# A change to a kernel

A Trainium2 kernel in Tile. Each change is traced through the code before it is run; then its result is given, and at the end why.

## The inputs

From the reference program:

~~~python
kernel_name = 'mk_xattn_seq_d1_seqx_r2_d3dc25'
_drawn_inputs = setup_inputs
def setup_inputs(seed: int=0):
    np.random.seed(seed)
    _w = jnp.asarray
    def _rec_inputs():
        import jax
        import jax.numpy as jnp
        _rk = jax.random.key(seed)
        x = -0.0003929 + 0.9999 * jax.random.normal(jax.random.fold_in(_rk, 1), (8, 512, 1024), jnp.float32)
        _lenS = 512 - jax.random.randint(jax.random.fold_in(_rk, 7), (8,), 0, max(1, 512 // 4) + 1, jnp.int32)
        _lenS2 = 512 - jax.random.randint(jax.random.fold_in(_rk, 8), (8,), 0, max(1, 512 // 4) + 1, jnp.int32)
        _ctx_2048P = jax.random.normal(jax.random.fold_in(_rk, 11), (8, 16, 1024), jnp.float32)
        _ctx_2048c = jax.random.dirichlet(jax.random.fold_in(_rk, 511), 0.3 * jnp.ones((16,), jnp.float32), (8, 512))
        _ctx_2048t = jnp.einsum('bsk,bkd->bsd', _ctx_2048c, _ctx_2048P)
        _ctx_2048t = _ctx_2048t * jax.lax.rsqrt(jnp.mean(jnp.square(_ctx_2048t)) + 1e-12) * 0.953939
        ctx_2048 = 2.81802e-05 + 1.00001 * (_ctx_2048t + 0.3 * jax.random.normal(jax.random.fold_in(_rk, 611), (8, 512, 1024), jnp.float32))
        return (x, ctx_2048)
    x, ctx_2048 = _rec_inputs()
    def _L0_xattn_setup():
        import jax, jax.numpy as jnp
        import numpy as np
        B, C1, C2, N = (8, 512, 512, 1024)
        D = C2 // 8
        key = jax.random.key(seed)
        ks = jax.random.split(key, 8)
        s1 = 1.0 / np.sqrt(C1)
        s2 = 1.0 / np.sqrt(C2)
        return {'x1': jax.random.normal(ks[0], (B, C1, N), jnp.float32), 'x2': jax.random.normal(ks[1], (B, C2, N), jnp.float32), 'Wq': jax.random.uniform(ks[2], (D, C1), jnp.float32, -s1, s1), 'bq': jax.random.uniform(ks[3], (D,), jnp.float32, -s1, s1), 'Wk': jax.random.uniform(ks[4], (D, C2), jnp.float32, -s2, s2), 'bk': jax.random.uniform(ks[5], (D,), jnp.float32, -s2, s2), 'Wv': jax.random.uniform(ks[6], (C1, C2), jnp.float32, -s2, s2), 'bv': jax.random.uniform(ks[7], (C1,), jnp.float32, -s2, s2)}
    _L0_xattn_all = _L0_xattn_setup()
    _L0_xattn_in = {k: v for k, v in _L0_xattn_all.items() if k in ('Wq', 'bq', 'Wk', 'bk', 'Wv', 'bv')}
    del _L0_xattn_all
    return {'x': x, 'ctx_2048': ctx_2048, 'L0_xattn_Wq': _L0_xattn_in['Wq'], 'L0_xattn_bq': _L0_xattn_in['bq'], 'L0_xattn_Wk': _L0_xattn_in['Wk'], 'L0_xattn_bk': _L0_xattn_in['bk'], 'L0_xattn_Wv': _L0_xattn_in['Wv'], 'L0_xattn_bv': _L0_xattn_in['bv']}
def setup_inputs(seed=0):
    import zlib
    import numpy as np
    out = dict(_drawn_inputs(seed))
    spreads = {}
    factors = {'L0_xattn_bq': 2.746, 'L0_xattn_bk': 8.0}
    for name, (base, spread) in spreads.items():
        noise = np.random.default_rng([zlib.crc32(name.encode()), seed]).standard_normal(out[name].shape)
        drawn = base * np.exp(spread * noise) if base else spread * noise
        out[name] = jnp.asarray(drawn.astype(out[name].dtype))
    for name, factor in factors.items():
        out[name] = (out[name] * factor).astype(out[name].dtype)
    return out
~~~

## The kernel

This version passes the check below. Parts that the changes do not touch are left out, as marked.

~~~python
from contextlib import ExitStack
import concourse.bass as bass
import concourse.tile as tile
from concourse import mybir
from concourse.bass import ts
from concourse.bass_isa import ReduceOp
from concourse._compat import with_exitstack
F32 = mybir.dt.float32
AF = mybir.ActivationFunctionType
ALU = mybir.AluOpType
@with_exitstack
def kernel_body(
# ... lines 13 to 22 left out
):
    nc = tc.nc
    P = 128
    B, C, N = x1.shape
# ... lines 27 to 29 left out
    MH = N // P // 2
    WARM = 7
    lo, hi = slice(0, D), slice(D, 2 * D)
    const = ctx.enter_context(tc.tile_pool(name="const", bufs=1))
    sb = ctx.enter_context(tc.tile_pool(name="sb", bufs=1))
# ... lines 35 to 40 left out
    ps_a = ctx.enter_context(
        tc.tile_pool(name="ps_a", bufs=1, space=bass.MemoryType.PSUM)
    )
# ... lines 44 to 47 left out
    w = {
        k: const.tile([P, 2, C // 2], F32, name=f"w_{k}")
        for k in ("11", "12", "21", "22", "S1", "S2", "S4")
# ... lines 51 to 55 left out
    def left_sums(a, *ks):
        for k in ks:
            if k == "S3":
                nc.vector.tensor_tensor(a["21"], a["11"], a["21"], ALU.subtract)
                a["S3"] = a["21"]
            elif k == "S4":
                nc.vector.tensor_tensor(a[k], a["12"], a["S2"], ALU.subtract)
            else:
                x, y = {"S1": ("21", "22"), "S2": ("11", "S1")}[k]
                nc.vector.tensor_tensor(a[k], a[x], a[y], ALU.subtract)
    def value_sums(*ks):
        for k in ks:
            out, x, y, op = {
                "S1": ("S1", "21", "22", ALU.add),
                "S2": ("S2", "S1", "11", ALU.subtract),
                "S3": ("21", "11", "21", ALU.subtract),
                "S4": ("S4", "12", "S2", ALU.subtract),
            }[k]
            nc.vector.tensor_tensor(w[out], w[x], w[y], op)
        w["S3"] = w["21"]
    class Batch:
        def __init__(self, b):
            self.b = b
            self.a, self.e, self.t, self.y, self.o = {}, {}, {}, {}, {}
            self.mx, self.top, self.den, self.few, self.rden, self.row = {}, {}, {}, {}, {}, {}
            self.tmp, self.bank = {}, {}
            self.inner = {}
            self.six = 2 <= b < B - 2
# ... lines 84 to 94 left out
    def sum_a(s, *ks):
        for k in ks:
            if k != "S3":
                s.a[k] = sb.tile([P, MH, C // 2], F32, tag=f"a{k}", name=f"a{k}_{s.b}")
        left_sums(s.a, *ks)
    def copied_s4(s):
        s.a["S4"] = sb.tile([P, MH, C // 2], F32, tag="aS4", name=f"aS4_{s.b}")
        nc.scalar.mul(s.a["S4"], s.a["S2"], -1.0)
    def add_s4(s):
        nc.gpsimd.dma_start(s.a["S4"], x2T[s.b, 0, 1], accum_op=ALU.add)
    def begin_s1(s):
        s.a["S1"] = sb.tile([P, MH, C // 2], F32, tag="aS1", name=f"aS1_{s.b}")
        nc.scalar.mul(s.a["S1"], s.a["22"], -1.0)
    def end_s1(s):
        nc.gpsimd.dma_start(s.a["S1"], x2T[s.b, 1, 0], accum_op=ALU.add)
    def negate(s, k):
        if k == "S2":
# ... lines 112 to 114 left out
        nc.scalar.mul(s.a[k], s.a["S1" if k == "S2" else "21"], -1.0)
# ... lines 116 to 132 left out
    def queries(s, bank=None):
        ps = project(s, "q", wq_sb, bank)
        s.q = sb.tile([P, N], F32, tag="q", name=f"q_{s.b}", bufs=2)
        def evict():
            halves = ((0, lo, hi), (1, hi, lo))
            for h, r, o in halves:
                nc.scalar.activation(
                    s.q[r, ts(h, H)], ps[r, :], AF.Identity, bias=bq_sb[r, :]
                )
            for h, r, o in halves:
                nc.sync.dma_start(s.q[o, ts(h, H)], s.q[r, ts(h, H)])
        return evict
# ... lines 145 to 176 left out
    def folds(s, h, kind, op, to=MH):
        for i in range(1, to):
            fold(s, h, i, kind, op)
            yield
# ... lines 181 to 183 left out
    def highest(s, h, halves=True):
        if halves:
            fold_halves(s, h, ALU.max)
        s.top[h] = sb.tile([P, H], F32, tag="top", name=f"top_{s.b}_{h}", bufs=2)
        nc.gpsimd.partition_all_reduce(s.top[h], s.mx[h][:, 0, :], P, ReduceOp.max)
# ... lines 189 to 202 left out
    def sum_1(s):
        t = s.t["T3"]
# ... lines 205 to 233 left out
    def first_exponentials(s, g, i):
        e = s.e[0][:, g, i, :]
        nc.vector.tensor_tensor(e, e, s.top[0], ALU.subtract)
        nc.scalar.activation(e, e, AF.Exp)
    def lower(s, h, i):
        e = s.e[h][:, :, i, :]
        top = s.top[h].unsqueeze(1).to_broadcast([P, 2, H])
        nc.vector.tensor_tensor(e, e, top, ALU.subtract)
    def lowers(s, h, of, to):
        for i in range(of, to):
            lower(s, h, i)
            yield
    def exponential(s, h, i):
        e = s.e[h][:, :, i, :]
        nc.scalar.activation(e, e, AF.Exp)
    def exponentials(s, h, i):
        lower(s, h, i)
        exponential(s, h, i)
    def right_sums(t, k):
        x, y, op = {
            "T1": ("12", "11", ALU.subtract),
            "T2": ("T1", "22", ALU.add),
            "T3": ("22", "12", ALU.add),
            "T2 of T3": ("T3", "11", ALU.subtract),
        }[k]
        nc.vector.tensor_tensor(t[k[:2]], t[x], t[y], op)
    def open_t(s):
        for n in ("T1", "T2"):
# ... lines 262 to 264 left out
        s.t["T3"] = s.t["12"]
    def copy_t4(s, parts=(0, 2)):
        if parts[0] == 0:
            s.t["T4"] = sb.tile([P, MH, H], F32, tag="eT4", name=f"eT4_{s.b}")
        t4 = s.t["T4"]
        for i in parts:
            nc.scalar.mul(t4[:, i : i + 2, :], s.t["21"][:, i : i + 2, :], -1.0)
    def add_t4(s):
        t4 = s.t["T4"]
        for i in (0, 2):
            nc.gpsimd.dma_start(t4[:, i : i + 2, :], s.t["T2"][:, i : i + 2, :], accum_op=ALU.add)
    def begin_t1(s):
        for i in (0, 2):
            nc.scalar.mul(s.t["T1"][:, i : i + 2, :], s.t["22"][:, i : i + 2, :], -1.0)
    def end_t1(s):
        for i in (0, 2):
            nc.gpsimd.dma_start(
                s.t["T1"][:, i : i + 2, :], s.t["T2"][:, i : i + 2, :], accum_op=ALU.add
            )
    def sum_t3(s, i):
        t3 = s.t["T3"][:, i : i + 2, :]
# ... lines 286 to 290 left out
    def copy_u1(s, j):
        if j == 0:
            s.tmp[1] = sb.tile([P, 2, H], F32, tag="y22" if s.six else "yT1", name=f"uy1_{s.b}")
# ... lines 294 to 301 left out
    def parts_6(s, k0):
        def part(j, k):
            nc.tensor.matmul(
                s.bank["a", j], s.a["S2"][:, k, ts(j, P)], s.t["T2"][:, k, :], start=False, stop=False, skip_group_check=True
# ... lines 306 to 328 left out
    def sum_y(s, k):
        y = s.y
        if k == "T2":
            for n in ("T1", "T2", "T4"):
                y[n] = sb.tile([P, 2, H], F32, tag=f"y{n}", name=f"y{n}_{s.b}")
            nc.vector.tensor_tensor(y["T2"], y["11"], y["T3"], ALU.add)
        else:
            nc.vector.tensor_tensor(y[k], y["22" if k == "T1" else "21"], y["T2"], ALU.subtract)
    def copy_yt4(s):
        nc.scalar.mul(s.y["T4"], s.y["T2"], -1.0)
    HALVES = left, right = slice(0, H // 2), slice(H // 2, H)
    MULT = {
        1: ("11", "11", "a", True),
        2: ("12", "21", "c", True),
        6: ("S2", "T2", "a", False),
        7: ("S3", "T3", "c", True),
        5: ("S1", "T1", "a", False),
        3: ("S4", "22", "a", False),
        4: ("22", "T4", "c", False),
    }
    def o_bank(s, bank):
        return {"a": "c", "c": "a"}[bank] if s.b == B - 1 else bank
    def multiply(s, stage, i, left, right, n_k, hook=None, rows=range(2)):
        ka, kb, bank, opens = MULT[i]
        if stage == "o":
            if i == 2:
                bank, opens = "c" if s.one else "p", False
            if bank != "p":
                bank = o_bank(s, bank)
        for j in rows:
            if opens:
                s.bank[bank, j] = ps_a.tile(
                    [P, H], F32, tag=f"{bank}{j}", name=f"ps_{stage}{bank}{j}_{s.b}_{i}"
                )
            ps = s.bank[bank, j]
            for k in range(n_k):
                nc.tensor.matmul(
                    ps,
                    left[ka][:, k, ts(j, P)],
                    right[kb][:, k, :],
                    start=opens and k == 0,
                    stop=i in (2, 3, 4) and k == n_k - 1,
                    skip_group_check=True,
                )
            if i in (1, 6, 5):
                if j == 0:
                    s.tmp[i] = sb.tile([P, 2, H], F32, tag=f"u{i}", name=f"u{stage}{i}_{s.b}")
                nc.scalar.copy(s.tmp[i][:, j, :], ps)
                if hook and j == 0:
                    hook()
    def multiply_o1(s):
        for j in range(2):
            s.bank["p", j] = ps = ps_s.tile([P, H], F32, tag="s", name=f"ps_o1{j}_{s.b}")
            for k in range(2):
                nc.tensor.matmul(
                    ps, w["11"][:, k, ts(j, P)], s.y["11"][:, k, :], start=k == 0, stop=False, skip_group_check=True
                )
            s.bank["a", j] = a = ps_a.tile([P, H], F32, tag=f"a{j}", name=f"ps_oa{j}_{s.b}_1")
# ... lines 387 to 394 stand in the diff
        streams = list(streams)
        while streams:
            for stream in list(streams):
                if next(stream, "end") == "end":
                    streams.remove(stream)
    def singly(*operations):
        for operation in operations:
            operation()
            yield
    def in_turn(*streams):
        for stream in streams:
# ... lines 406 to 413 stand in the diff
        v = {f"{p + 1}{q + 1}": x[:, ts(q, MH // 2), ts(p, P)] for p in range(2) for q in range(2)}
        sums = sb.tile([P, 4, MH // 2, P], F32, tag=tag, name=f"aI{i}_{s.b}")
        s.inner[i] = v
        for z, (k, x, y, op) in enumerate(LEFT_SUM if i in (1, 2) else LEFT):
            v[k] = sums[:, z]
            nc.vector.tensor_tensor(v[k], v[x], v[y], op)
            yield
    def inner_left(s, i, x, tag):
        weave(left_stream(s, i, x, tag))
    def right_stream(s, i, x, *tags):
        half = x.shape[1] // 2
        v = {f"{q + 1}{r + 1}": x[:, ts(q, half), ts(r, H // 2)] for q in range(2) for r in range(2)}
        last = 4 // len(tags)
        shape = [P, last, half, H // 2]
        sums = [sb.tile(shape, F32, tag=t, name=f"eI{i}{t}_{s.b}") for t in tags]
        if i in (1, 2):
            for z, k in enumerate(("T1", "T2", "T4", "T3")):
# ... lines 431 to 439 stand in the diff
                yield
            return
        both, t2, t4 = sums[0][:, 0:2], sums[-1][:, last - 2], sums[-1][:, last - 1]
        part = x.rearrange("p (q k) (r n) -> p q k r n", q=2, r=2)
        nc.vector.tensor_tensor(
            both, part[:, :, :, 1, :], part[:, 0].rearrange("p k r n -> p r k n"), ALU.subtract
        )
        s.inner[i, "t"] = v | {"T1": both[:, 0], "T3": both[:, 1], "T2": t2, "T4": t4}
        yield
        nc.vector.tensor_tensor(t2, both[:, 0], v["22"], ALU.subtract)
        yield
        nc.vector.tensor_tensor(t4, v["21"], t2, ALU.add)
        yield
    def inner_right(s, i, x, *tags):
        weave(right_stream(s, i, x, *tags))
    def inner_product(s, i, z, ps, opens, *copies):
        ka, kb, _, _ = MULT[z]
        n_k = s.inner[i][ka].shape[1]
        for k in range(n_k):
            nc.tensor.matmul(
                ps,
                s.inner[i][ka][:, k, :],
                s.inner[i, "t"][kb][:, k, :],
                start=opens and k == 0,
                stop=z in (2, 3, 4) and k == n_k - 1,
                skip_group_check=True,
            )
        for copy in copies:
            nc.scalar.copy(copy, ps)
    def inner_parts(s, i):
        ks = ("third", "chain") if i in ((1, 6, 7) if s.six else (2, 7)) else ("chain", "third")
        of = {k: ps_s.tile([P, H], F32, tag="s", name=f"ps_i{i}{k}_{s.b}")[:, left] for k in ks}
        return of["chain"], of["third"]
    def left_values(i, k):
        x = w[k]
        inner_w[i] = v = {f"{p + 1}{q + 1}": x[:, q : q + 1, ts(p, P)] for p in range(2) for q in range(2)}
        if i == "o3":
            sums = sb.tile([P, 4, 1, P], F32, tag="aS1", name=f"w_I{k}")
        else:
            sums = const.tile([P, 4, 1, P], F32, name=f"w_I{k}")
        for z, (k, x, y, op) in enumerate(LEFT):
            v[k] = sums[:, z]
            nc.vector.tensor_tensor(v[k], v[x], v[y], op)
            yield
    ORDER573 = (
        (5, 0), (5, 1), (7, 1), (7, 7), (5, 2), (3, 7), (3, 1), (7, 6), (7, 2), (3, 6), (5, 3), (7, 5), (7, 4),
        (3, 2), (7, 3), (3, 4), (3, 5), (4, 2), (4, 3), (3, 3), (4, 0), (4, 1), (4, 4), (4, 5),
    )
    def multiply_573(s):
        s.inner["o7"], s.inner["o3"] = inner_w["o7"], inner_w["o3"]
        a = [ps_a.tile([P, H], F32, tag=f"a{j}", name=f"ps_oa{j}_{s.b}_7") for j in range(2)]
        chain, third = inner_parts(s, "o7")
        d = [ps_s.tile([P, H], F32, tag="s", name=f"ps_od{j}_{s.b}_3") for j in range(2)]
        for j in range(2):
            s.bank["a", j], s.bank["d", j] = a[j], d[j]
        v = sb.tile([P, H], F32, tag="top", name=f"vo73_{s.b}", bufs=2)
# ... lines 496 to 518 left out
        for x in ORDER573:
            if x[0] == 5:
                j, k = divmod(x[1], 2)
                ps = s.bank["c", j]
                nc.tensor.matmul(
                    ps,
                    w["S1"][:, k, ts(j, P)],
                    s.y["T1"][:, k, :],
# ... lines 527 to 534 left out
            elif x[0] == 4:
                part, k = divmod(x[1], 2)
                if x[1] == 2:
                    s.bank["last"] = last = ps_a.tile([P, H], F32, tag="c0", name="ps_last")
# ... lines 539 to 542 left out
                nc.tensor.matmul(
                    ps[:, n],
                    w["22"][:, k, ts(j, P)],
                    s.y["T4"][:, k, n],
# ... lines 547 to 566 left out
    def multiply_57(s, hook):
        s.inner["o7"] = inner_w["o7"]
        on, fresh = o_bank(s, "a"), o_bank(s, "c")
        bank = [ps_a.tile([P, H], F32, tag=f"{fresh}{j}", name=f"ps_o{fresh}{j}_{s.b}_7") for j in range(2)]
        s.bank[fresh, 0], s.bank[fresh, 1] = b0, b1 = bank
        chain, third = inner_parts(s, "o7")
        if s.one:
            v = sb.tile([P, H], F32, tag="top", name=f"vo7_{s.b}", bufs=2)[:, left]
        else:
            v = sb.tile([P, 2, H], F32, tag="aI3", name=f"vo7_{s.b}")[:, 0, left]
        s.tmp[5] = sb.tile([P, 2, H], F32, tag="u5", name=f"uo5_{s.b}")
        def plain(i, j, *ks):
            ps, (ka, kb) = s.bank[on, j], (("S1", "T1"), ("S4", "22"))[i == 3]
# ... lines 580 to 591 left out
        inner_product(s, "o7", 1, chain, True, b0[:, left])
        inner_product(s, "o7", 7, third, True, v)
        hook(0)
        plain(5, 1, 0)
        inner_product(s, "o7", 6, chain, False, b1[:, left])
        hook(1)
        inner_product(s, "o7", 2, b0[:, left], False)
        plain(5, 1, 1)
        inner_product(s, "o7", 5, chain, False, b0[:, right])
        inner_product(s, "o7", 4, b1[:, left], False)
        nc.scalar.copy(b1[:, right], chain)
        plain(3, 0, 0)
        inner_product(s, "o7", 3, b0[:, right], False)
# ... lines 605 to 610 left out
    def multiply_seeded(s, i, v_tag, hooks={}, bank=None):
        bank = bank or MULT[i][2]
        def fresh(j):
            s.bank[bank, j] = ps = ps_a.tile(
                [P, H], F32, tag=f"{bank}{j}", name=f"ps_y{bank}{j}_{s.b}_{i}"
            )
            return ps
        b0 = fresh(0)
        chain, third = inner_parts(s, i)
        if v_tag == "top" or s.b == B - 1 and v_tag == "r":
            v = sb.tile([P, H], F32, tag="top", name=f"v{i}_{s.b}", bufs=2)[:, left]
        else:
            v = sb.tile([P, 2, H], F32, tag=v_tag, name=f"v{i}_{s.b}")[:, 0, left]
        seeded = s.six and i == 5
        if seeded:
            nc.scalar.copy(third, s.v6)
        def step(z, ps, opens, out=None, of=None):
            inner_product(s, i, z, ps, opens)
            if out is not None:
                nc.scalar.copy(out, of)
            if z in hooks:
                hooks[z]()
        step(1, chain, True, b0[:, left], chain)
        step(7, third, not seeded, v, third)
        if s.six and i == 6:
            s.v6 = v
        b1 = fresh(1)
        step(6, chain, False, b1[:, left], chain)
        step(2, b0[:, left], False)
        step(5, chain, False, b0[:, right], chain)
        step(4, b1[:, left], False, b1[:, right], chain)
        step(3, b0[:, right], False)
        def complete(b1=b1):
            b = b1.rearrange("p (a n) -> p a n", a=2)
            nc.vector.tensor_tensor(b, b, v.unsqueeze(1).to_broadcast([P, 2, H // 2]), ALU.add)
        return complete
# ... lines 647 to 658 left out
    def multiply_41(s):
# ... lines 660 to 671 left out
        if last:
            v = sb.tile([P, H], F32, tag="top", name=f"v41_{s.b}", bufs=2)
# ... lines 674 to 676 left out
        c0, c1, f0, f1 = ([x[:, left], x[:, right]] for x in (*c, four0, four1))
# ... lines 678 to 685 left out
        else:
            chain, third = inner[0][:, left], inner[1][:, left]
            if s.six:
                nc.scalar.mul(third, s.v6, -1.0)
            steps = {
                (4, 1): (chain, True, [(f0[0], chain)]),
                (4, 7): (third, not s.six, [(v4, third)]),
# ... lines 693 to 695 left out
        steps |= {
# ... lines 697 to 700 left out
            ("o1", 1): (c1[0], False, [(c0[0], c1[0]), (v1, c1[1])]),
            ("o1", 6): (c1[0], False, [(c1[1], c1[0])]),
            ("o1", 2): (c0[0], False, []),
            ("o1", 4): (c1[0], False, []),
            ("o1", 5): (c1[1], False, [(c0[1], c1[1])]),
            ("o1", 3): (c0[1], False, []),
# ... lines 707 to 731 left out
    def join_67(s):
        nc.vector.tensor_tensor(s.tmp[6], s.tmp[6], s.tmp[7], ALU.add)
    def copy_7(s, j):
        if j == 0:
            s.tmp[7] = sb.tile([P, 2, H], F32, tag="u1", name=f"uy7_{s.b}")
        nc.scalar.mul(s.tmp[7][:, j, :], s.bank["c", j], -1.0)
    def evict_t3(s):
        s.y["T3"] = y = sb.tile([P, 2, H], F32, tag="y12", name=f"yT3_{s.b}")
        for j in range(2):
            nc.vector.tensor_tensor(
                y[:, j, :], s.tmp[7][:, j, :], s.bank["c", j], ALU.subtract
            )
    def scale_y(s, *ks):
        for k in ks:
            rden = s.rden[k in ("T3", "22")].unsqueeze(1).to_broadcast([P, 2, H])
            nc.vector.tensor_tensor(s.y[k], s.y[k], rden, ALU.mult)
    RESULT = {"11": ("c", 1), "22": ("c", 5), "12": ("a", None), "21": ("c", 6)}
    def evict_y(s, k):
        bank, add = RESULT[k]
        if k == "21" and s.one:
            bank = "four"
        if k == "22":
            bank, add = "a", 6
        s.y[k] = y = sb.tile([P, 2, H], F32, tag=f"y{k}", name=f"y{k}_{s.b}")
        for j in (1, 0) if bank == "four" else range(2):
            if k == "21":
                nc.vector.tensor_tensor(y[:, j, :], s.tmp[add][:, j, :], s.bank[bank, j], ALU.subtract)
            else:
                nc.vector.tensor_tensor(y[:, j, :], s.bank[bank, j], s.tmp[add][:, j, :], ALU.add)
# ... lines 761 to 769 left out
    def evict_o(s, k, hook=None, rows=range(2)):
        bank, add = RESULT[k] if k != "11" else ("c" if s.one else "p", None)
# ... lines 772 to 784 left out
        if add is None:
            o = sb.tile([P, 2, H], F32, tag="u1" if k == "11" else "r", name=f"r{k}_{s.b}")
# ... lines 787 to 790 left out
        else:
            u = s.tmp[add]
            o = sb.tile([P, 2, H], F32, tag="y12", name=f"o{k}_{s.b}") if k == "21" else u
# ... lines 794 to 801 left out
        if hook is None and k in ("12", "22"):
# ... lines 803 to 821 left out
    def sums(s, h):
# ... lines 823 to 850 left out
    def head(s):
# ... lines 852 to 875 left out
        tiles = range(CT)
        head_queries(s, x1_sb, 0, slice(0, H), "c1")(*tiles)
        head_keys(s, left, "c0")(*tiles)
# ... lines 879 to 890 left out
        for i, bank in ((2, "a"), (3, "c")):
            copy = scores(s, 0, i, bank)
            for g in range(2):
                nc.vector.tensor_tensor(f[:, 0, :], f[:, 0, :], copy.ps[g], ALU.max)
            if i == 2:
                copy()
        copy(0)
        nc.vector.tensor_copy(s.e[0][:, 1, 3, :], copy.ps[1])
        highest(s, 0, halves=False)
        sum_a(s, "S1")
        more_queries[0](2, 3)
        more_queries[1](*tiles)
        load_x(states[1], x1)
        copies = [scores(s, 1, 0, parts=(left,)), scores(s, 1, 1, "c", parts=(left,))]
        for copy in copies:
            copy.score(right)
        copies.append(scores(s, 1, 2))
        copies.pop(0)()
        copies.append(scores(s, 1, 3))
        for g in range(2):
            for i in range(MH):
                first_exponentials(s, g, i)
        for copy in copies:
            copy()
        fold(s, 0, 1, "sum", ALU.add)
        fold(s, 0, 2, "sum", ALU.add)
        fold(s, 1, 1, "max", ALU.max)
    def head_second(s, n):
        fold(s, 1, 2, "max", ALU.max)
        value_sums("S1", "S2")
        fold(s, 1, 3, "max", ALU.max)
        evict = queries(n)
        load_x(n, x2)
        evict()
        highest(s, 1)
        sum_a(s, "S2")
        value_sums("S3")
        for i in range(MH - 1):
            exponentials(s, 1, i)
    def scores_and(n, h, i_bank, bank, project):
        for i in range(MH):
            if n.b == B - 1 and h == 0 and i == 3:
                scores(n, h, i, "a")()
            else:
                scores(n, h, i, bank if i == i_bank else None)()
        return project()
    def nothing():
        pass
    def period(s, n, nn, nnn):
        late = s.b >= 1
        five = late and n is not None
        def first(i, rows=range(2)):
            multiply(s, "y", i, s.a, s.t, MH, rows=rows)
        def second(i):
            if i == 1:
                multiply_o1(s)
            else:
                multiply(s, "o", i, w, s.y, 2)
        def next_queries():
            evict = queries(nn, "c0")
            load_x(nn, x2)
            if late:
                return evict
            evict()
        def next_keys():
# ... lines 956 to 972 stand in the diff
                highest(n, 0)
            return then
        def while_11(j):
            if five and j == 0 and nn:
                exponential(n, 0, 3)
        def while_57(j):
            if nn:
                exponential(n, 1, j)
            elif j == 0:
                exponential(n, 0, 3)
            else:
                exponential(n, 1, 0)
        def early_s2():
            negate(n, "S2")
            add_11(n, "S2")
        if not s.t:
            open_t(s)
        if s.b == 0:
            multiply(s, "y", 1, s.a, s.t, MH, hook=lambda: negate(s, "S3"))
            add_11(s, "S3")
            head_second(s, n)
            half_sums(s, slice(0, 1), "T1", "T2")
            half_sums(s, slice(1, 2), "T1", "T2")
            exponentials(s, 1, MH - 1)
            half_sums(s, slice(2, 3), "T1", "T2")
            copied_s4(s)
            add_s4(s)
            copy_t4(s)
            half_sums(s, slice(3, 4), "T1", "T2")
            fold(s, 0, 3, "sum", ALU.add)
            load_a(n, "11")
            weave(left_stream(s, 5, s.a["S1"], "i2"))
            first(2)
            total(s, 0)
            evict_y(s, "11")
            more_keys = keys_parts(n)
            more_keys(0, 1, 2, 3)
            load_x(nn, x1)
            parts_6(s, 0)
            parts_6(s, 2)
            sum_e(s, "T3")
            weave(right_stream(s, 5, s.t["T1"], "y21", "u5"))
            total_1(s)
            add_t4(s)
            load_a(n, "21", "22")
            scores_0()
            shares(s, 0)
            weave(left_stream(s, 7, s.a["S3"], "yT4"), right_stream(s, 7, s.t["T3"], "yT1", "yT2"))
            complete_5 = multiply_seeded(s, 5, "r")
            value_sums("S4")
            weave(left_stream(s, 3, s.a["S4"], "aI3"), right_stream(s, 3, s.t["22"], "eT1"))
            complete_5()
            complete_7 = multiply_seeded(s, 7, "y12")
            fold(n, 0, 1, "max", ALU.max)
            complete_7()
            copy_7(s, 0)
            fold(n, 0, 2, "max", ALU.max)
            fold(n, 0, 3, "max", ALU.max)
            highest(n, 0)
            shares(s, 1)
            complete_3 = multiply_seeded(s, 3, "r", {7: lambda: copy_7(s, 1)}, "c")
            join_67(s)
            evict_y(s, "22")
            weave(left_values("o7", "21"))
            lower(n, 0, 0)
            lower(n, 0, 1)
            complete_3()
            evict_t3(s)
            weave(left_stream(s, 4, s.a["22"], "a12"), right_stream(s, 4, s.t["T4"], "eT2"))
            scale_y(s, "11", "T3", "22")
        else:
            complete_1 = multiply_seeded(s, 1, "y11", {4: lambda: copied_s4(s)} if s.b > 1 else {2: lambda: exponential(s, 1, 3)})
# ... lines 1045 to 1054 stand in the diff
                    sum_t3(s, 2)
                else:
                    t3 = s.t["T3"][:, 2:4, :]
                    nc.vector.tensor_tensor(t3, t3, s.t["22"][:, 2:4, :], ALU.add)
            if n:
                for leave in s.leave:
# ... lines 1061 to 1068 stand in the diff
                weave(left_stream(s, 6, s.a["S2"], "i2"), right_stream(s, 6, s.t["T2"], "yT2", "y21"))
            else:
                if s.b == 1:
                    weave(sums_5[0], left_values("o1", "11"))
                if n and nn is None:
                    next(sums_5[1])
                    weave(sums_5[0])
                weave(*sums_5)
            if n is None:
                invert(s, 0)
                spread(s, 0)
                weave(left_stream(s, 7, s.a["S3"], "yT4"))
            complete_2 = multiply_seeded(
                s, 2, "yT1" if s.six else "y22", {5: lambda: copy_u1(s, 0), 4: lambda: copy_u1(s, 1)}
            )
            if n is None:
                copy_t4(s)
                add_t4(s)
                inner_left(s, 4, s.a["22"], "a12")
            if s.b > 1:
                total_1(s)
            complete_2()
            evict_y(s, "11")
            if early:
                invert(s, 0)
            if s.six:
                multiply_seeded(s, 6, "top", {6: lambda: copy_t4(s, (0,)), 4: lambda: copy_t4(s, (2,))})
            else:
                if n:
# ... lines 1098 to 1127 stand in the diff
                for leave in s.leave:
                    leave()
            if n:
                sums_3 = right_stream(s, 3, s.t["22"], "eT1")
# ... lines 1132 to 1147 stand in the diff
                scale_y(s, "11")
                inner_right(s, "o1", s.y["11"], "i2")
            complete_3 = multiply_seeded(s, 3, "r", hooks, "c")
            if n is None:
                scale_y(s, "11")
                inner_right(s, "o1", s.y["11"], "i2")
            if n is None:
                right_4 = right_stream(s, 4, s.t["T4"], "eT2")
# ... lines 1156 to 1163 stand in the diff
            if not s.six:
                sums_4.insert(0, left_stream(s, 4, s.a["22"], "a12"))
            if n:
                weave(*sums_4)
            complete_3()
            evict_t3(s)
        if n:
            if s.b:
                load_a(n, "11")
            if nn is None:
                load_x(n, x1)
            if nn:
                scores_and(n, 1, 2, "a", nothing)
            else:
                scores(n, 1, 0)()
                scores(n, 1, 1)()
                third = scores(n, 1, 2, "a")
                third(0)
                scores(n, 1, 3)()
                third(1)
            if s.b == 0:
                exponential(n, 0, 0)
            if nn:
                if s.b:
                    begin_s1(n)
                    end_s1(n)
                next_keys()
        if five and nn is None:
            scale_y(s, "T3")
            fold(n, 1, 1, "max", ALU.max)
            sum_y(s, "T2")
            fold(n, 1, 2, "max", ALU.max)
        elif five:
            scale_y(s, "11")
            weave(
                right_stream(s, "o1", s.y["11"], "i2"),
                in_turn(singly(lambda: scale_y(s, "T3")), folds(n, 1, "max", ALU.max, 2)),
            )
            sum_y(s, "T2")
            fold(n, 1, 2, "max", ALU.max)
            scale_y(s, "22")
        else:
            if late:
                scale_y(s, "T3", "22")
            sum_y(s, "T2")
            if s.b == 0:
                sum_y(s, "T1")
        hooks = {}
        if s.b == 0:
            hooks = {6: lambda: exponential(n, 0, 1), 4: lambda: copy_first(n, 0)}
        if five:
            fold(n, 1, 3, "max", ALU.max)
# ... lines 1216 to 1221 stand in the diff
            if s.six:
                exponential(n, 0, 2)
            if nn is None:
                begin_s1(n)
                end_s1(n)
        elif late:
            weave(multiply_41(s))
        else:
            multiply_seeded(s, 4, "r", hooks)()
            begin_s1(n)
            end_s1(n)
        if n:
            load_a(n, "12")
        if nn:
            load_a(nn, "21", "22")
        evict_y(s, "21")
        scale_y(s, "21")
        if five and nn:
            nc.gpsimd.dma_start(s.y["T4"], s.y["21"], accum_op=ALU.add)
        if n is None:
            sum_y(s, "T1")
        if five:
            if nn is None:
                scale_y(s, "22")
# ... lines 1246 to 1252 stand in the diff
            sum_y(s, "T4")
        if n is None:
            sum_y(s, "T4")
            inner_right(s, "o7", s.y["T3"], "eT1")
        if s.b == 0:
            second(1)
        if s.b == 0:
            exponentials(n, 0, 2)
            lower(n, 0, 3)
            add_tile(n, 0, 2)
            inner_right(s, "o7", s.y["T3"], "eT1")
            weave(folds(n, 1, "max", ALU.max))
            highest(n, 1)
            inner_left(n, 1, n.a["11"], "i2")
        second(6)
        if s.b == 0:
            exponential(n, 0, 3)
        if five and not s.six:
            exponential(n, 0, 2)
        if s.b == 0:
            negate(n, "S3")
        elif n:
            add_x1(s, "21")
        else:
            nc.gpsimd.dma_start(s.x[:, 2:4, 0:H], s.tmp[6], accum_op=ALU.add)
        second(2)
        if n is None:
            weave(left_values("o3", "S4"))
        evict_o(s, "11", while_11 if n else None)
        if s.b == 0:
            add_tile(n, 0, 3)
            add_x1(s, "21")
        if n:
            if five:
# ... lines 1287 to 1293 stand in the diff
            multiply_573(s)
        elif late:
            complete_7 = multiply_57(s, while_57)
            if five:
# ... lines 1298 to 1303 stand in the diff
            add_11(n, "S3")
            exponentials(n, 1, 0)
        if n is None:
            pass
        elif late:
            if s.six:
                sums_n1 = right_stream(n, 1, n.e[0][:, 0], "yT2", "yT1")
                next(sums_n1)
            complete_7()
        else:
# ... lines 1314 to 1321 stand in the diff
                if not n.six:
                    sum_e(n, "T1")
                sum_t3(n, 0)
                sum_t3(n, 2)
                if n.six:
                    begin_t1(n)
        if five:
            leave()
        if s.b == 0:
            exponentials(n, 1, 1)
            exponentials(n, 1, 2)
        if n:
            weave(
                in_turn(
                    sums_n1 if s.six else right_stream(n, 1, n.e[0][:, 0], "yT1", "yT2"),
                    singly(*([lambda: lower(n, 1, 3)] if s.b == 0 else [])),
                    right_stream(n, 2, n.e[0][:, 1], "eT4"),
                ),
                left_stream(n, 2, n.a["12"], "aI3" if n.b > 1 else "aS4"),
            )
            last = evict_o(s, "12")
            if five:
                negate(n, "S3")
                add_11(n, "S3")
            n.leave = [last] if five else [leave, last]
            second(4)
            if five:
                total_0(n)
            else:
                total(n, 0)
            evict_o(s, "21")
        else:
            finish(s)
    inner_w = {}
    states = [Batch(b) for b in range(B)] + [None, None, None]
    with tc.manual_schedule():
        head(states[0])
        for b in range(B):
            period(*states[b : b + 4])
_OUT = (8, 512, 1024)
def kernel(x, ctx_2048, L0_xattn_Wq, L0_xattn_bq, L0_xattn_Wk, L0_xattn_bk, L0_xattn_Wv, L0_xattn_bv):
    import numpy as _np
    import concourse.bacc as _bacc
    import concourse.tile as _tile
    from concourse.bass_utils import run_bass_kernel_spmd as _run
    w = _np.stack([_np.asarray(L0_xattn_Wq), _np.asarray(L0_xattn_Wk)]).reshape(2, 64, 4, 128).transpose(3, 0, 2, 1)
    w = w.reshape(128, 2, 256)
    bqk = _np.stack([_np.asarray(L0_xattn_bq), _np.asarray(L0_xattn_bk)] * 2).reshape(2, 2, 64).transpose(0, 2, 1)
    bqk = bqk.reshape(128, 2, 1)
    bv = _np.asarray(L0_xattn_bv).reshape(2, 2, 128).transpose(2, 0, 1)
    laid = {
        "x1": _np.asarray(x),
        "x2": _np.asarray(ctx_2048),
        "x2T": _np.asarray(ctx_2048).reshape(8, 2, 256, 2, 4, 128).transpose(0, 1, 3, 5, 4, 2),
        "x1h": _np.asarray(x)[0, :, :512],
        "x2h": _np.asarray(ctx_2048)[0].reshape(512, 2, 2, 256).transpose(2, 0, 1, 3).reshape(2, 512, 512),
        "wqk": _np.concatenate([w, bqk, bv, _np.zeros((128, 2, 13), _np.float32)], axis=2).transpose(1, 0, 2),
# ... lines 1379 to 1391 left out
~~~

## The check

Each version is built for the chip and then run in the instruction-level simulator with its race detector on. The run must end, and the outputs must be finite and agree with the reference within bounds. A version can fail by a data race, a semaphore race, a deadlock, NaN or inf, wrong values, a read of memory that it has not written, or a refusal by the build. The simulator fills memory that was never written with NaN and refuses most reads of bytes that still belong to an earlier tile. Tile gives a tile its slot at its first write; tiles of one tag take their slots in the order in which the code first writes them, while other ready work may be reordered; a deadlock over slots is found when the kernel is built. The race detector takes semaphore waits and drains, with what follows from them, as order. Queue order serves between TensorE's matmuls and transposes, except in the row-tile case below; on another engine it does not order a compute instruction's write after an earlier compute instruction's read, whatever the distance. It also counts as data races, when nothing orders them, two engines on one PSUM bank and 32-partition quadrant, reads included; two matmuls from different row tiles of one tiling mode into one bank and quadrant; and two Pool instructions in which different Q7 cores both read or both write the same 16 partitions, the cores being counted from each operand's start partition. A wait on an engine's compute instruction covers its earlier compute instructions. Most reads of SBUF or PSUM bytes last written under another tensor's name are refused, padding included.

## Change 1, to the kernel above

~~~diff
--- before.py
+++ after.py
@@ -387,8 +387,8 @@
             nc.scalar.copy(a, ps)
     LEFT = (
         ("S3", "11", "21", ALU.subtract),
+        ("S2", "S3", "22", ALU.subtract),
         ("S1", "21", "22", ALU.add),
-        ("S2", "11", "S1", ALU.subtract),
         ("S4", "12", "S2", ALU.add),
     )
     def weave(*streams):
@@ -406,8 +406,8 @@
             yield from stream
     LEFT_SUM = (
         ("S3", "21", "11", ALU.subtract),
+        ("S2", "22", "S3", ALU.subtract),
         ("S1", "21", "22", ALU.subtract),
-        ("S2", "11", "S1", ALU.subtract),
         ("S4", "12", "S2", ALU.subtract),
     )
     def left_stream(s, i, x, tag):
@@ -431,9 +431,9 @@
                 v[k] = sums[z // last][:, z % last]
             s.inner[i, "t"], s.inner[i, "m"] = v, sums[-1][:, last - 2 : last]
             for k, x, y, op in (
+                ("T3", "22", "12", ALU.add),
+                ("T2", "T3", "11", ALU.subtract),
                 ("T1", "12", "11", ALU.subtract),
-                ("T3", "22", "12", ALU.add),
-                ("T2", "T1", "22", ALU.add),
                 ("T4", "21", "T2", ALU.subtract),
             ):
                 nc.vector.tensor_tensor(v[k], v[x], v[y], op)
@@ -956,17 +956,17 @@
             keys(nn)
             if nnn:
                 load_x(nnn, x1)
-        def scores_0():
+        def scores_0(*sums):
             then = scores_and(n, 0, 1, "c", next_queries if nn else nothing)
             if s.six:
                 copy_u6(s, 0)
                 copy_u6(s, 1)
                 nc.gpsimd.dma_start(s.tmp[6], s.tmp[1], accum_op=ALU.add)
                 add_t4(s)
-                weave(folds(n, 0, "max", ALU.max), right_stream(s, 7, s.t["T3"], "yT1", "yT2"))
+                weave(folds(n, 0, "max", ALU.max), *sums)
                 highest(n, 0)
             elif s.b:
-                sums_7 = right_stream(s, 7, s.t["T3"], "yT1", "yT2")
+                sums_7, = sums
                 if nn is None:
                     next(sums_7)
                 weave(sums_7, folds(n, 0, "max", ALU.max))
@@ -1045,10 +1045,13 @@
             early = s.b > 1 and n is not None
             complete_1()
             sum_e(s, *(("T2 of T3",) if s.six else ("T2",) if early else ("T1", "T2")))
+            if s.six:
+                end_t1(s)
             sums_5 = (
                 left_stream(s, 5, s.a["S1"], "i2"),
-                right_stream(s, 5, s.t["T1"], "aI3" if s.six else "y21", "u1"),
+                right_stream(s, 5, s.t["T1"], "aI3", "y21") if s.six else right_stream(s, 5, s.t["T1"], "y21", "u1"),
             )
+            sums_7 = right_stream(s, 7, s.t["T3"], "yT1", "yT2")
             if not early:
                 sum_t3(s, 0)
                 if n:
@@ -1061,8 +1064,6 @@
                     leave()
             if n and not early:
                 invert(s, 0)
-            if s.six:
-                end_t1(s)
             if s.b > 1:
                 add_s4(s)
             if s.six:
@@ -1098,30 +1099,35 @@
                     copy_t4(s)
                     add_t4(s)
                 first(6)
-            if n:
-                weave(left_stream(s, 7, s.a["S3"], "yT4"))
             if s.six:
-                weave(*sums_5)
-            else:
+                weave(left_stream(s, 7, s.a["S3"], "yT4"), sums_7)
+            else:
+                if n:
+                    weave(left_stream(s, 7, s.a["S3"], "yT4"))
                 if s.b == 1:
                     sum_a(s, "S4")
                     total_1(s)
             if n:
                 if nn is None:
                     spread(s, 0)
-                evict_q = scores_0()
+                evict_q = scores_0(*(sums_5 if s.six else (sums_7,)))
                 if nn:
                     spread(s, 0)
             if n is None:
-                weave(right_stream(s, 7, s.t["T3"], "yT1", "yT2"), left_stream(s, 3, s.a["S4"], "aI3"))
-            complete_5 = multiply_seeded(
-                s, 5, "r" if s.six else "top", {6: evict_q} if five and nn else {}, "a"
-            )
+                weave(sums_7, left_stream(s, 3, s.a["S4"], "aI3"))
+            if s.six:
+                complete_7 = multiply_seeded(s, 7, "y12", {6: evict_q})
+            else:
+                complete_5 = multiply_seeded(s, 5, "top", {6: evict_q} if five and nn else {}, "a")
             if n and nn is None:
                 weave(left_stream(s, 3, s.a["S4"], "aI3"))
             if s.six:
                 inner_left(s, 4, s.a["22"], "a12")
-            complete_5()
+                complete_7()
+                copy_7(s, 0)
+                copy_7(s, 1)
+            else:
+                complete_5()
             if s.b > 1:
                 shares(s, 1)
             if n is None:
@@ -1132,16 +1138,23 @@
                 next(sums_3)
                 if s.b == 1:
                     shares(s, 1)
-                weave(*([left_stream(s, 3, s.a["S4"], "aI3")] if nn else []), sums_3)
+                weave(*([left_stream(s, 3, s.a["S4"], "yT2" if s.six else "aI3")] if nn else []), sums_3)
                 lower(n, 0, 0)
             else:
                 inner_right(s, 3, s.t["22"], "eT1")
-            complete_7 = multiply_seeded(s, 7, "y12")
-            complete_7()
-            hooks = {7: lambda: copy_7(s, 1)}
+            hooks = {}
+            if s.six:
+                complete_5 = multiply_seeded(s, 5, "r", {}, "a")
+                join_67(s)
+                complete_5()
+                evict_y(s, "22")
+            else:
+                complete_7 = multiply_seeded(s, 7, "y12")
+                complete_7()
+                hooks[7] = lambda: copy_7(s, 1)
+                copy_7(s, 0)
             if n:
                 hooks |= {6: lambda: exponential(n, 0, 0), 4: lambda: exponential(n, 0, 1)}
-            copy_7(s, 0)
             if n:
                 lower(n, 0, 1)
             if n and nn is None:
@@ -1156,8 +1169,9 @@
                 next(right_4)
             if s.six:
                 lower(n, 0, 2)
-            join_67(s)
-            evict_y(s, "22")
+            else:
+                join_67(s)
+                evict_y(s, "22")
             if n is None:
                 weave(right_4)
             sums_4 = [right_stream(s, 4, s.t["T4"], "eT2")]
@@ -1216,6 +1230,8 @@
             products = multiply_41(s)
             next(products)
             highest(n, 1)
+            sums_o7 = right_stream(s, "o7", s.y["T3"], "eT1")
+            next(sums_o7)
             next(products, None)
             if nn:
                 copy_yt4(s)
@@ -1246,7 +1262,7 @@
             sum_y(s, "T1")
             weave(
                 in_turn(lowers(n, 0, 2 + s.six, MH), lowers(n, 1, 0, 2)),
-                right_stream(s, "o7", s.y["T3"], "eT1"),
+                sums_o7,
             )
         if s.b == 0:
             add_tile(n, 0, 1)
@@ -1287,7 +1303,8 @@
                 sums_1 = left_stream(n, 1, n.a["11"], "i2")
                 next(sums_1)
                 weave(
-                    sums_1, singly(lambda: lower(n, 1, 2), *([] if nn else [lambda: sum_y(s, "T4")]))
+                    sums_1,
+                    singly(lambda: lower(n, 1, 2), *([] if nn else [lambda: sum_y(s, "T4")]), lambda: lower(n, 1, 3)),
                 )
         if n is None:
             inner_right(s, "o3", s.y["22"], "eT2")
@@ -1298,6 +1315,7 @@
                 if nn is None:
                     exponential(n, 1, 1)
                 exponential(n, 1, 2)
+                exponential(n, 1, 3)
                 early_s2()
         else:
             complete_7 = multiply_57(s, lambda j: early_s2() if j else None)
@@ -1314,8 +1332,6 @@
             complete_7()
         if n:
             leave = evict_o(s, "22")
-        if five:
-            exponentials(n, 1, 3)
         if five:
             open_t(n)
             if nn:
~~~

### Trace

**Step 1. The hunks, in order.**
- `LEFT`, `LEFT_SUM`: S2 comes from S3, and the slots S1 and S2 swap.
- `right_stream` for products 1 and 2: T3 comes first, and T2 is taken from T3.
- `scores_0(*sums)`: the streams woven with the folds become arguments.
- Period start: `end_t1` moves up; for six batches R5 takes tags `aI3`, `y21` instead of `aI3`, `u1`; `sums_7` is created early.
- Six batches: product 7 runs before product 5, with `evict_q` as its hook. `copy_7` moves forward.
- L3 takes `yT2` for six batches. Product 5 follows, then `join_67`, `complete_5`, `evict_y(s, "22")`.
- `sums_o7` (tag `eT1`) has its first operation inside the product 4 / o1 section.
- `lower(n, 1, 3)` and `exponential(n, 1, 3)` move forward.

**Step 2. Algebra.** In `LEFT`, S2 was 11-(21+22) and is now (11-21)-22, which is equal. In `LEFT_SUM` it was 11-(21-22) and is now 22-(21-11), equal too. In `right_stream`, T2 was (12-11)+22 and is now (22+12)-11. Each sum used as an operand is written by an earlier entry of its own loop, and the products look up by name through `v`. Only rounding changes.

**Step 3. Which tile does `next(sums_n1)` open now?** With tags `"yT2", "yT1"`, T1 and T2 lie in `sums[0]`, and T4 and T3 in `sums[1]`. The first write is now T3, in tag `yT1`. The older tile there is `y["T1"]`, last read by `plain(5, 1, ...)` in `multiply_57`, which is called earlier. The slot comes free without help from a later line.

**Step 4. Arguments of `scores_0`.** Batch 0 passes none and takes neither printed branch. Batches 1 and 6 pass `(sums_7,)`, which `sums_7, = sums` unpacks. Batches 2 to 5 pass the two streams of `sums_5`. Batch 7 does not call it. `s.t["T3"]` is evaluated early but was bound by `open_t`, and the generator body runs only after `sum_t3`.

**Step 5. `end_t1` moved.** It accumulates T2 into T1, where `begin_t1` left -22. T2 is written by `sum_e(s, "T2 of T3")` on the line before, and Tile orders the DMA after it. The result is 12-11 as before.

**Step 6. SBUF tags in a middle trip, b = 2.**
- `yT1`: R1 is read by product 1, v2 by `complete_2()`, then R7 opens.
- `yT2`: R6 is read by product 6, R7 by product 7, then L3 opens, and `y["T2"]` comes after product 3.
- `aI3`: L2 is read by product 2, R5 by product 5.
- `y21`: R6, then R5, then `y["21"]`.
- `u1`: `tmp[7]` no longer meets an R5 there, so the early `copy_7` is free.
- `y12`: v7 is read by `complete_7()` before `evict_t3`.
- `i2`: L6, then L5, then R of o1.

All these tiles hold 1024 floats per partition, or share the tag with tiles that size. Each first write follows the older tile's last reader in the code.

**Step 7. PSUM banks in the same trip.** `scores_0` first calls `scores_and`, which runs `next_queries`, whose line is `evict = queries(nn, "c0")`. For `late` it returns `evict` unrun. So a query tile `ps` is live in `c0`, and its only readers are the two activations `s.q[r, ts(h, H)], ps[r, :]` inside `evict`. The body of `project` is left out; the argument `"c0"` matches the printed tags `f"{bank}{j}"`, and the passing code's calls treat it as a bank of `ps_a`, whose pool has `bufs=1`.

The old code gave the hook to product 5 with bank `"a"`, so product 5 opened `a0` and `a1` while `c0` held the queries. Product 7 opened `c0` after they had left.

**Step 8. Is `c0` free when product 7 opens it now?** The call is `multiply_seeded(s, 7, "y12", {6: evict_q})`, with no bank argument. `MULT[7]` gives `"c"`, so `b0 = fresh(0)` has tag `c0`. The steps run as follows:
- `step(1, chain, True, b0[:, left], chain)`: matmuls into `chain`, then `nc.scalar.copy(b0[:, left], chain)`. This is the first write of the new `c0` and needs the slot.
- `step(7, ...)`: third product, copied to v.
- `step(6, chain, False, b1[:, left], chain)`: and only then `hooks[6]()`, which is `evict_q`.

The slot of `c0` is released only once both query activations have read the old `ps`. They stand behind the copy into `b0` on the same ScalarE stream, and the Trainium skill's PSUM page calls that queue strict FIFO. The copy waits for the activations, and the activations are behind the copy. The body stands under `tc.manual_schedule()`, so the written order is taken as the issue order.

**Step 9. Does another trip escape?** Batches 2 to 5 all have `nn`, so each repeats the cycle; batch 2 meets it first. Batches 1 and 6 keep product 5 in bank `a`. Batch 7 has no queries. `c1` is not involved.

**Step 10. Remaining places.** `tmp[7]` is written by both `copy_7` calls before `join_67`. The DMA of `tmp[1]` into `tmp[6]` is issued in `scores_0`, before the join and before `y["22"]` takes tag `y22`. Product 5 opens `a0`, `a1` after `copy_u6` has read them. v6 is still held in one of the two `top` buffers, beside `top` of (n, 0), when product 5 seeds from it; `highest(n, 1)` comes later. `sums_o7` reads `y["T3"]` after its scaling and opens `eT1` after product 3 has read R3. `lower(n, 1, 3)` precedes `exponential(n, 1, 3)`. None of these adds a fault.

**Step 11. Weighing.** The sums keep their values and the SBUF tags of step 6 are handed over in order. The one fault is the cycle over slot `c0`: the accumulator of product 7 is first written before the hook that empties the queries out of that bank. It is met while the build allocates slots, before any value exists. The doubt is whether the scheduler could lift the activations ahead of the copy, and the unseen body of `project`. The forecast is a deadlock found at build time in batch 2.

Verdict before the run: it deadlocks (chance of passing: 14 in 100).

### Result

The version deadlocked.

~~~text
DeadlockException: Deadlock detected!
Tile ps_yc0_2_7_1510 (needed by I-1516, InstTensorCopy from kernel.py::630) is waiting for a slot of tag 'c0' of pool 'ps_a' (bufs=1); all of that tag's slots are held by ps_q_4_1471.
If the tiles on a line above must be live at the same time, raise bufs= for their tag or give some of them another tag.
  line 1404, in kernel: with _tile.TileContext(nc) as tc:
~~~

## Trying a fix

Steps 7 and 8 found this fault: in batch 2, ps_yc0_2_7_1510 needs tag 'c0' for the copy I-1516, while ps_q_4_1471 holds its only slot until evict_q runs in hook 6. The query activations must be issued before product 7 opens c0.

~~~diff
--- before.py
+++ after.py
@@ -1117,5 +1117,6 @@
                 weave(sums_7, left_stream(s, 3, s.a["S4"], "aI3"))
             if s.six:
-                complete_7 = multiply_seeded(s, 7, "y12", {6: evict_q})
+                evict_q()
+                complete_7 = multiply_seeded(s, 7, "y12")
             else:
                 complete_5 = multiply_seeded(s, 5, "top", {6: evict_q} if five and nn else {}, "a")
~~~

Both reads of the query tile now stand ahead of the first copy into the new c0, so its slot comes free without a later line; batches 2 to 5 share the cure. The q tag has two buffers, and the older one has served its scores. Left-out lines may hide another fault, such as a slot or an accumulation bit disturbed by running product 7 before product 5, but the printed handovers look sound. Chance of passing: 84 in 100.

The patched version passed the check.

The patched version passes, so `evict_q()` before product 7 cures the fault, and no slot or accumulation-bit fault that the forecast feared shows in the check; it was not run on a chip. Product 7 stays ahead of product 5. What is given up is the later place of the query activations on ScalarE: they now stand ahead of all the copies of product 7, not only of those after hook 6. The other use of the hook, in product 5 with bank `"a"`, needs no mending.

## Why change 1 failed

The deciding rule is the check's own slot rule: a tile takes its slot at its first write, and a tag with one slot hands it over only after the old tile's last read. Here the old tile's reads stand behind that first write on the same ScalarE stream, and the scheduler does not lift them ahead, so they can never free the slot. Before the change the hook stood in product 5, whose bank is `"a"`, and product 7 opened its own bank only afterwards.

On a chip. The build stops while the instructions are being ordered, so no program exists and nothing reaches a chip.

The trace in hindsight. Steps 7 and 8 decided it, and step 9 named the batch where it is first met. Step 7 rested on the left-out body of `project`; the message's holder and tag settle that guess. The doubt in step 11, that the scheduler might lift the activations ahead of the copy, is settled too: it did not. Step 10's claim about `copy_u6` rests on an unseen body. The pass of the patched version shows that the remaining reordering, tags and early sums give no second failure in the simulator.

To carry over. When products are reordered and a deferred eviction moves as a hook from one to another, check that the new host does not first write, before the hook runs, a tile that needs the slot which the eviction must empty. This holds for any tag with no other slot free, in PSUM or SBUF, where a fixed issue order holds the eviction behind that first write, as `tc.manual_schedule()` does here on ScalarE.
